# Attention and feed-forward phase rescheduled unit by unit, with every engine held to written order

A Trainium2 kernel in Tile, reviewed for correctness before it was run.

## The reference

~~~python
import numpy as np
import jax
import jax.numpy as jnp
def _softmax(x, axis=-1):
    return jax.nn.softmax(x, axis=axis)
def _gelu(x):
    return jax.nn.gelu(x, approximate=True)
def _silu(x):
    return jax.nn.silu(x)
def _sigmoid(x):
    return jax.nn.sigmoid(x)
def _layernorm(x, axis=-1, eps=1e-05):
    m = jnp.mean(x, axis=axis, keepdims=True)
    v = jnp.var(x, axis=axis, keepdims=True)
    return (x - m) / jnp.sqrt(v + eps)
def _scatter_add(tgt, idx, src, axis=0):
    return tgt.at[idx].add(src)
def _segment_sum(src, seg, n):
    return jax.ops.segment_sum(src, seg, n)
kernel_name = 'mk_decoder_postln_d1_seqx_r4_1e8efe'
def setup_inputs(seed: int=0):
    np.random.seed(seed)
    _w = jnp.asarray
    def _rec_inputs():
        import jax
        import jax.numpy as jnp
        _rk = jax.random.key(seed)
        x = 7.22e-05 + 1 * jax.random.normal(jax.random.fold_in(_rk, 1), (16, 112, 1024), jnp.float32)
        _lenS = 112 - jax.random.randint(jax.random.fold_in(_rk, 7), (16,), 0, max(1, 112 // 4) + 1, jnp.int32)
        _lenS2 = 375 - jax.random.randint(jax.random.fold_in(_rk, 8), (16,), 0, max(1, 375 // 4) + 1, jnp.int32)
        _ctx_4096P = jax.random.normal(jax.random.fold_in(_rk, 11), (16, 16, 1024), jnp.float32)
        _ctx_4096c = jax.random.dirichlet(jax.random.fold_in(_rk, 511), 0.3 * jnp.ones((16,), jnp.float32), (16, 375))
        _ctx_4096t = jnp.einsum('bsk,bkd->bsd', _ctx_4096c, _ctx_4096P)
        _ctx_4096t = _ctx_4096t * jax.lax.rsqrt(jnp.mean(jnp.square(_ctx_4096t)) + 1e-12) * 0.953939
        ctx_4096 = 4.13588e-05 + 0.999923 * (_ctx_4096t + 0.3 * jax.random.normal(jax.random.fold_in(_rk, 611), (16, 375, 1024), jnp.float32))
        return (x, ctx_4096)
    x, ctx_4096 = _rec_inputs()
    def _L0_attn_setup():
        import jax, jax.numpy as jnp
        import numpy as np
        K_FACTOR = 0.5
        key = jax.random.key(seed)
        k1, k2, k3, k4 = jax.random.split(key, 4)
        B, S, H, I = (1, 512, 1024, 2752)
        x = jax.random.normal(k1, (B, S, H), dtype=jnp.float32)
        w_gate = jax.random.normal(k2, (I, H), dtype=jnp.float32) * 0.02
        w_up = jax.random.normal(k3, (I, H), dtype=jnp.float32) * 0.02
        w_down = jax.random.normal(k4, (H, I), dtype=jnp.float32) * 0.02
        return {'x': x, 'w_gate': w_gate, 'w_up': w_up, 'w_down': w_down}
    _L0_attn_all = _L0_attn_setup()
    _L0_attn_in = {k: v for k, v in _L0_attn_all.items() if k in ('w_gate', 'w_up', 'w_down')}
    del _L0_attn_all
    def _L0_xattn_setup():
        import jax, jax.numpy as jnp
        import numpy as np
        DIM = 1024
        NUM_HEADS = 32
        NUM_KV_HEADS = 8
        HEAD_DIM = DIM // NUM_HEADS
        KV_DIM = DIM // (NUM_HEADS // NUM_KV_HEADS)
        B, S = (1, 512)
        key = jax.random.key(seed)
        ks = jax.random.split(key, 7)
        w_scale = DIM ** (-0.5)
        return {'query': jax.random.normal(ks[0], (B, S, DIM), jnp.float32), 'key': jax.random.normal(ks[1], (B, S, DIM), jnp.float32), 'value': jax.random.normal(ks[2], (B, S, DIM), jnp.float32), 'Wq': jax.random.normal(ks[3], (DIM, DIM), jnp.float32) * w_scale, 'Wk': jax.random.normal(ks[4], (DIM, KV_DIM), jnp.float32) * w_scale, 'Wv': jax.random.normal(ks[5], (DIM, KV_DIM), jnp.float32) * w_scale, 'Wo': jax.random.normal(ks[6], (DIM, DIM), jnp.float32) * w_scale}
    _L0_xattn_all = _L0_xattn_setup()
    _L0_xattn_in = {k: v for k, v in _L0_xattn_all.items() if k in ('Wq', 'Wk', 'Wv', 'Wo')}
    del _L0_xattn_all
    def _L0_ffn_setup():
        import jax, jax.numpy as jnp
        import numpy as np
        IN_FEATURES = 1024
        OUT_FEATURES = 1024
        GROUP_SIZE = 128
        PACKED_COLS = IN_FEATURES // 8
        GROUP_COUNT = IN_FEATURES // GROUP_SIZE
        def _dequantize(qweight, qscale, qzeros):
            out_f, packed_cols = qweight.shape
            in_f = packed_cols * 8
            shifts = jnp.arange(0, 32, 4, dtype=jnp.int32)
            w_int = (qweight[:, :, None] >> shifts & 15).reshape(out_f, in_f).astype(jnp.float32)
            w_int = w_int[:, :IN_FEATURES]
            gids = jnp.arange(IN_FEATURES, dtype=jnp.int32) // GROUP_SIZE
            scales = qscale[gids].T
            zeros = qzeros[gids].astype(jnp.float32).T
            return (w_int - zeros) * scales
        key = jax.random.key(seed)
        k1, k2, k3, k4 = jax.random.split(key, 4)
        x = jax.random.normal(k1, (4, 512, IN_FEATURES), dtype=jnp.float32)
        qweight = jax.random.randint(k2, (OUT_FEATURES, PACKED_COLS), jnp.iinfo(jnp.int32).min, jnp.iinfo(jnp.int32).max, dtype=jnp.int32)
        qscale = (jax.random.uniform(k3, (GROUP_COUNT, OUT_FEATURES), dtype=jnp.float32) + 0.5) * 0.01
        qzeros = jax.random.randint(k4, (GROUP_COUNT, OUT_FEATURES), 0, 16, dtype=jnp.int32)
        return {'x': x, 'qweight': qweight, 'qscale': qscale, 'qzeros': qzeros}
    _L0_ffn_all = _L0_ffn_setup()
    _L0_ffn_in = {k: v for k, v in _L0_ffn_all.items() if k in ('qweight', 'qscale', 'qzeros')}
    del _L0_ffn_all
    return {'x': x, 'ctx_4096': ctx_4096, 'L0_attn_w_gate': _L0_attn_in['w_gate'], 'L0_attn_w_up': _L0_attn_in['w_up'], 'L0_attn_w_down': _L0_attn_in['w_down'], 'L0_xattn_Wq': _L0_xattn_in['Wq'], 'L0_xattn_Wk': _L0_xattn_in['Wk'], 'L0_xattn_Wv': _L0_xattn_in['Wv'], 'L0_xattn_Wo': _L0_xattn_in['Wo'], 'L0_ffn_qweight': _L0_ffn_in['qweight'], 'L0_ffn_qscale': _L0_ffn_in['qscale'], 'L0_ffn_qzeros': _L0_ffn_in['qzeros']}
def reference(x, ctx_4096, L0_attn_w_gate, L0_attn_w_up, L0_attn_w_down, L0_xattn_Wq, L0_xattn_Wk, L0_xattn_Wv, L0_xattn_Wo, L0_ffn_qweight, L0_ffn_qscale, L0_ffn_qzeros):
    import jax
    import jax.numpy as jnp
    def _L0_attn_ref(x, w_gate, w_up, w_down):
        import jax, jax.numpy as jnp
        import numpy as np
        K_FACTOR = 0.5
        s = jax.nn.silu(jnp.einsum('bsh,ih->bsi', x, w_gate))
        B, S, I = s.shape
        k = int(K_FACTOR * I)
        _, idx = jax.lax.top_k(-jnp.abs(s), k)
        flat = s.reshape(B * S, I)
        rows = jnp.arange(B * S)[:, None]
        flat = flat.at[rows, idx.reshape(B * S, k)].set(0.0)
        s = flat.reshape(B, S, I)
        s = s * jnp.einsum('bsh,ih->bsi', x, w_up)
        return jnp.einsum('bsi,hi->bsh', s, w_down)
    def _L0_xattn_ref(query, key, value, Wq, Wk, Wv, Wo):
        import jax, jax.numpy as jnp
        import numpy as np
        DIM = 1024
        NUM_HEADS = 32
        NUM_KV_HEADS = 8
        HEAD_DIM = DIM // NUM_HEADS
        KV_DIM = DIM // (NUM_HEADS // NUM_KV_HEADS)
        B, S = (1, 512)
        b, sq, _ = query.shape
        _, sk, _ = key.shape
        rep = NUM_HEADS // NUM_KV_HEADS
        q = (query @ Wq).reshape(b, sq, NUM_HEADS, HEAD_DIM).transpose(0, 2, 1, 3)
        k = (key @ Wk).reshape(b, sk, NUM_KV_HEADS, HEAD_DIM).transpose(0, 2, 1, 3)
        v = (value @ Wv).reshape(b, sk, NUM_KV_HEADS, HEAD_DIM).transpose(0, 2, 1, 3)
        k = jnp.repeat(k, rep, axis=1)
        v = jnp.repeat(v, rep, axis=1)
        scale = HEAD_DIM ** (-0.5)
        scores = jnp.einsum('bhqd,bhkd->bhqk', q, k) * scale
        probs = jax.nn.softmax(scores, axis=-1)
        out = jnp.einsum('bhqk,bhkd->bhqd', probs, v)
        out = out.transpose(0, 2, 1, 3).reshape(b, sq, DIM)
        return out @ Wo
    def _L0_ffn_ref(x, qweight, qscale, qzeros):
        import jax, jax.numpy as jnp
        import numpy as np
        IN_FEATURES = 1024
        OUT_FEATURES = 1024
        GROUP_SIZE = 128
        PACKED_COLS = IN_FEATURES // 8
        GROUP_COUNT = IN_FEATURES // GROUP_SIZE
        def _dequantize(qweight, qscale, qzeros):
            out_f, packed_cols = qweight.shape
            in_f = packed_cols * 8
            shifts = jnp.arange(0, 32, 4, dtype=jnp.int32)
            w_int = (qweight[:, :, None] >> shifts & 15).reshape(out_f, in_f).astype(jnp.float32)
            w_int = w_int[:, :IN_FEATURES]
            gids = jnp.arange(IN_FEATURES, dtype=jnp.int32) // GROUP_SIZE
            scales = qscale[gids].T
            zeros = qzeros[gids].astype(jnp.float32).T
            return (w_int - zeros) * scales
        w = _dequantize(qweight, qscale, qzeros).astype(jnp.bfloat16)
        y = jnp.einsum('bsi,oi->bso', x.astype(jnp.bfloat16), w)
        return y.astype(x.dtype)
    x = _layernorm(x + _L0_attn_ref(x, L0_attn_w_gate, L0_attn_w_up, L0_attn_w_down), axis=-1)
    x = _layernorm(x + _L0_xattn_ref(x, ctx_4096, ctx_4096, L0_xattn_Wq, L0_xattn_Wk, L0_xattn_Wv, L0_xattn_Wo), axis=-1)
    x = _layernorm(x + _L0_ffn_ref(x, L0_ffn_qweight, L0_ffn_qscale, L0_ffn_qzeros), axis=-1)
    return x
_drawn_inputs = setup_inputs
def setup_inputs(seed=0):
    import zlib
    import numpy as np
    out = dict(_drawn_inputs(seed))
    spreads = {}
    factors = {}
    for name, (base, spread) in spreads.items():
        noise = np.random.default_rng([zlib.crc32(name.encode()), seed]).standard_normal(out[name].shape)
        drawn = base * np.exp(spread * noise) if base else spread * noise
        out[name] = jnp.asarray(drawn.astype(out[name].dtype))
    for name, factor in factors.items():
        out[name] = (out[name] * factor).astype(out[name].dtype)
    return out
~~~

## The kernel before

This version passed the check below.

~~~python
from collections import deque
from contextlib import ExitStack, contextmanager
import concourse.bass as bass
import concourse.tile as tile
from concourse import mybir
from concourse.bass import ds, ts
from concourse.masks import make_identity
from concourse._compat import with_exitstack
F32 = mybir.dt.float32
BF16 = mybir.dt.bfloat16
I32 = mybir.dt.int32
U16 = mybir.dt.uint16
U8 = mybir.dt.uint8
I8 = mybir.dt.int8
AF = mybir.ActivationFunctionType
ALU = mybir.AluOpType
AX = mybir.AxisListType
PSUM = bass.MemoryType.PSUM
DRAM = bass.MemoryType.DRAM
P = 128
B, S, D = 16, 112, 1024
NT = B * S
TT = NT // P
KC = D // P
FF = 2752
TOPK = FF // 2
SK = 375
KP, NKP = 125, 3
NH, NKV, HD = 32, 8, 32
REP = NH // NKV
KVD = NKV * HD
GB = 2
GT = GB * S
NG = 8
EPS = 1e-5
SCALE = HD ** (-0.5)
GATE_CHUNKS = [(0, 464), (464, 464), (928, 456), (1384, 456), (1840, 456), (2296, 456)]
UP_CHUNKS = [(0, 512), (512, 512), (1024, 512), (1536, 512), (2048, 384), (2432, 320)]
FK = -(-FF // P)
NV = 928
NA = FF - NV
PIECES = 4
def layer_norm(nc, pool, y, out, negh):
    n = y.shape[0]
    st = pool.tile([P, 2, 6], F32, tag="ln_st", name="ln_st")
    mv = pool.tile([P, 2], F32, tag="ln_mv", name="ln_mv")
    rstd = pool.tile([P, 1], F32, tag="ln_rstd", name="ln_rstd")
    for i in range(2):
        nc.vector.bn_stats(st[:n, i, :], y[:, ts(i, D // 2)])
    nc.vector.bn_aggr(mv[:n], st[:n].rearrange("p a b -> p (a b)"))
    nc.vector.tensor_scalar(rstd[:n], mv[:n, 1:2], EPS, None, ALU.add)
    nc.gpsimd.tensor_tensor(rstd[:n], rstd[:n], negh[:n], ALU.pow)
    nc.vector.tensor_scalar(out, y, mv[:n, 0:1], rstd[:n], ALU.subtract, ALU.mult)
@contextmanager
def as_written(nc, tc):
    block = nc.cur_bb.bb
    first = len(block.instructions)
    yield
    last = {}
    for ins in block.instructions[first:]:
        if ins.engine in last:
            tc.add_manual_dep(
                ins, last[ins.engine].name,
                mybir.DependencyInfo(mybir.DependencyClass.NoSync, mybir.DependencyReason.DATA),
                reason="as written",
            )
        last[ins.engine] = ins
def gates_keys_up(nc, tc, ident, xT, wg, wu, wd, ctxT, wk, wv, s_d, m_d, hT_d, k_d, v_d, left):
    io_ctx, ps_ctx, kv_ctx, search_ctx, w_ctx = (ExitStack() for _ in range(5))
    io = io_ctx.enter_context(tc.tile_pool(name="g_io", bufs=2, side="right"))
    ps_g = ps_ctx.enter_context(tc.tile_pool(name="ps_g", bufs=6, space=PSUM))
    ps_t = ps_ctx.enter_context(tc.tile_pool(name="ps_t", bufs=2, space=PSUM))
    kvp = kv_ctx.enter_context(tc.tile_pool(name="g_kv", bufs=1, side="left"))
    work = search_ctx.enter_context(tc.tile_pool(name="g_work", bufs=1, side="left"))
    rows = search_ctx.enter_context(tc.tile_pool(name="g_rows", bufs=3, side="left"))
    small = search_ctx.enter_context(tc.tile_pool(name="g_small", bufs=3, side="left"))
    wpool = w_ctx.enter_context(tc.tile_pool(name="g_w", bufs=1, side="right"))
    one = work.tile([P, 1], I32, tag="one", name="one")
    nc.vector.memset(one, 1)
    unit = work.tile([P, 1], BF16, tag="unit", name="unit")
    nc.vector.memset(unit, 1.0)
    wg_sb = wpool.tile([P, KC, FF], F32, tag="wg", name="wg_sb")
    wk_sb = kvp.tile([P, KC, KVD], F32, tag="wk", name="wk_sb")
    wv_sb = kvp.tile([P, KC, KVD], F32, tag="wv", name="wv_sb")
    xts, acts = {}, {}
    def load_x(t, why):
        xts[t] = io.tile([P, KC, P], F32, tag="xT", name=f"{why}xT_{t}")
        nc.sync.dma_start(xts[t], xT[t])
    def gate_chunk(t, c):
        off, w = GATE_CHUNKS[c]
        if c == 0 and t + 1 < TT:
            load_x(t + 1, "g")
        pg = ps_g.tile([P, 512], F32, tag="pg", name=f"pg_{t}_{c}")
        for kc in range(KC):
            nc.tensor.matmul(
                pg[:, :w], xts[t][:, kc, :], wg_sb[:, kc, ds(off, w)],
                start=(kc == 0), stop=(kc == KC - 1),
            )
        def evacuate():
            s = io.tile([P, 512], F32, tag="s", name=f"s_{t}_{c}", bufs=4)
            nc.scalar.activation(s[:, :w], pg[:, :w], AF.Sigmoid)
            nc.vector.tensor_mul(s[:, :w], s[:, :w], pg[:, :w])
            nc.gpsimd.dma_start(s_d[t][:, ds(off, w)], s[:, :w])
        return evacuate
    ctxs = {}
    def load_ctx(b):
        ctxs[b] = kvp.tile([P, KC, SK], F32, tag="ctx", name=f"ctx_{b}", bufs=2)
        nc.sync.dma_start(ctxs[b], ctxT[b])
    def kv_unit(b, u):
        if u == 0 and b + 1 < B:
            load_ctx(b + 1)
        if u == 2 and b % 2 and b // 2 < len(UP_CHUNKS):
            off, w = UP_CHUNKS[b // 2]
            nc.sync.dma_start(wu_sb[0][:, :, ds(off, w)], wu[:, :, ds(off, w)])
        c = ctxs[b]
        pk = ps_g.tile([P, 512], F32, tag="pg", name=f"pk_{b}_{u}")
        if u < 2:
            n, w, to = P, SK, k_d[b, :, u, :]
            for kc in range(KC):
                nc.tensor.matmul(
                    pk[:, :SK], wk_sb[:, kc, ts(u, P)], c[:, kc, :],
                    start=(kc == 0), stop=(kc == KC - 1),
                )
        else:
            n, w, to = KP, KVD, v_d[b, :, u - 2, :]
            for kc in range(KC):
                nc.tensor.matmul(
                    pk[:KP, :KVD], c[:, kc, ts(u - 2, KP)], wv_sb[:, kc, :],
                    start=(kc == 0), stop=(kc == KC - 1),
                )
        def evacuate():
            o = kvp.tile([P, SK], F32, tag="kv", name=f"kv_{b}_{u}", bufs=2)
            nc.scalar.copy(o[:n, :w], pk[:n, :w])
            nc.gpsimd.dma_start(to, o[:n, :w])
        return evacuate
    ups = [(t, c) for t in range(TT) for c in range(len(UP_CHUNKS))]
    sm, turned = {}, {}
    def load_up(n):
        if n >= len(ups):
            return
        t, c = ups[n]
        off, w = UP_CHUNKS[c]
        if c == 0:
            load_x(t, "u")
        s = io.tile([P, 512], F32, tag="s", name=f"us_{t}_{c}", bufs=4)
        m = io.tile([P, 512], BF16, tag="um", name=f"um_{t}_{c}", bufs=2)
        nc.sync.dma_start(s[:, :w], s_d[t][:, ds(off, w)])
        nc.sync.dma_start(m[:, :w], m_d[t][:, ds(off, w)])
        nc.gpsimd.tensor_tensor(s[:, :w], s[:, :w], m[:, :w], ALU.mult)
        sm[t, c] = s
    def up_chunk(n):
        t, c = ups[n]
        off, w = UP_CHUNKS[c]
        if n == 0:
            load_up(0)
        load_up(n + 1)
        pu = ps_g.tile([P, 512], F32, tag="pg", name=f"pu_{t}_{c}")
        for kc in range(KC):
            nc.tensor.matmul(
                pu[:, :w], xts[t][:, kc, :], wu_sb[0][:, kc, ds(off, w)],
                start=(kc == 0), stop=(kc == KC - 1),
            )
        def evacuate():
            s = sm[t, c]
            nc.vector.tensor_mul(s[:, :w], s[:, :w], pu[:, :w])
        return evacuate
    def turn(n):
        t, c = ups[n]
        off, w = UP_CHUNKS[c]
        h = sm.pop((t, c))
        k0, nk = off // P, -(-w // P)
        pt = ps_t.tile([P, 4, P], F32, tag="pt", name=f"pt_{t}_{c}")
        hT = io.tile([P, 4, P], F32, tag="hT", name=f"hT_{t}_{c}", bufs=2)
        for k in range(nk):
            r = min(P, w - k * P)
            nc.tensor.transpose(pt[:r, k, :], h[:, ds(k * P, r)], ident)
        whole = w // P
        nc.scalar.copy(hT[:, :whole, :], pt[:, :whole, :])
        nc.gpsimd.dma_start(hT_d[t][:, k0 : k0 + whole, :], hT[:, :whole, :])
        if nk > whole:
            r = w % P
            nc.scalar.copy(hT[:r, whole, :], pt[:r, whole, :])
            nc.gpsimd.dma_start(hT_d[t][:r, k0 + whole, :], hT[:r, whole, :])
    state = {}
    def load_row(t):
        acts[t] = rows.tile([P, FF], F32, tag="a", name=f"a_{t}")
        nc.sync.dma_start(acts[t], s_d[t])
    def start(t):
        nc.scalar.activation(acts[t], acts[t], AF.Abs)
        st = {k: small.tile([P, 1], F32, tag=k, name=f"{k}_{t}") for k in ("nlt", "sgn")}
        for k in ("cand", "next", "rej"):
            st[k] = small.tile([P, 1], I32, tag=k, name=f"{k}_{t}")
        nc.vector.memset(st["cand"].bitcast(F32), 2.0)
        state[t] = st
    def count(t, bit):
        st, a = state[t], acts[t]
        cand = st["cand"].bitcast(F32)
        jv = work.tile([P, NV], U8, tag="jv", name=f"jv_{t}")
        ja = work.tile([P, NA], I8, tag="ja", name=f"ja_{t}")
        nc.scalar.activation(
            ja, a[:, NV:], AF.Sign, bias=cand, scale=-1.0, accum_out=st["sgn"]
        )
        nc.vector.tensor_scalar(
            jv, a[:, :NV], cand, -(TOPK - 1 - NA / 2), ALU.is_lt, ALU.add, accum_out=st["nlt"]
        )
        nc.vector.tensor_scalar(st["next"], st["cand"], (1 << bit) >> 1, None, ALU.bitwise_xor)
    def update(t, bit):
        st = state[t]
        nc.vector.tensor_scalar(st["rej"], st["nlt"], -2.0, st["sgn"], ALU.mult, ALU.is_lt)
        nc.vector.tensor_scalar(
            st["cand"], st["rej"], bit, st["next"], ALU.logical_shift_left, ALU.bitwise_xor
        )
    def finish(t):
        st, a = state.pop(t), acts.pop(t)
        e = work.tile([P, FF], BF16, tag="e", name=f"e_{t}")
        c = work.tile([P, FF], U16, tag="c", name=f"c_{t}")
        m = work.tile([P, FF], BF16, tag="m", name=f"m_{t}")
        late = c.bitcast(BF16)
        for k in ("p", "over", "left"):
            st[k] = small.tile([P, 1], F32, tag=k, name=f"{k}_{t}")
        cand = st["cand"].bitcast(F32)
        n = FF // PIECES
        def value():
            nc.vector.tensor_copy(st["p"], cand)
            nc.vector.tensor_tensor(st["cand"], st["p"].bitcast(I32), one, ALU.add)
            nc.vector.tensor_scalar(m, a, cand, None, ALU.is_lt, ALU.add, accum_out=st["nlt"])
            nc.vector.tensor_scalar(
                st["sgn"], st["nlt"], float(TOPK - 1), cand, ALU.is_le, ALU.mult
            )
            nc.vector.tensor_scalar(st["over"], st["nlt"], float(TOPK - 1), None, ALU.is_gt)
            nc.vector.tensor_scalar(st["left"], st["nlt"], -1.0, float(TOPK), ALU.mult, ALU.add)
            nc.vector.tensor_max(st["p"], st["p"], st["sgn"])
        def equal():
            nc.vector.tensor_scalar(e, a, st["p"], None, ALU.is_equal)
        def above():
            nc.vector.tensor_scalar(m, a, st["p"], None, ALU.is_gt)
        def rank(i):
            at = ts(i, n)
            nc.vector.tensor_tensor_scan(
                c[:, at], unit.to_broadcast([P, n]), e[:, at],
                c[:, i * n - 1 : i * n] if i else 0.0, ALU.mult, ALU.add,
            )
        def behind_left():
            nc.vector.tensor_scalar(
                st["left"], c[:, FF - 1 :], st["over"], st["left"], ALU.mult, ALU.add
            )
            nc.vector.tensor_scalar(late, c, st["left"], None, ALU.is_gt)
        def mask(i):
            at = ts(i, n)
            nc.gpsimd.tensor_tensor(e[:, at], e[:, at], late[:, at], ALU.mult)
            nc.gpsimd.tensor_tensor(m[:, at], m[:, at], e[:, at], ALU.add)
            if i == PIECES - 1:
                nc.gpsimd.dma_start(m_d[t], m)
                found.add(t)
        pieces.extend([value, equal, above])
        pieces.extend(lambda i=i: rank(i) for i in range(PIECES))
        pieces.append(behind_left)
        pieces.extend(lambda i=i: mask(i) for i in range(PIECES))
    wu_sb = []
    def swap():
        w_ctx.close()
        wpool = w_ctx.enter_context(tc.tile_pool(name="u_w", bufs=1, side="right"))
        wu_sb.append(wpool.tile([P, KC, FF], F32, tag="wu", name="wu_sb"))
    stream = deque()
    for t in range(TT):
        for c in range(len(GATE_CHUNKS)):
            stream.append((GATE_CHUNKS[c][1], lambda t=t, c=c: gate_chunk(t, c)))
        if t == TT - 2:
            stream.append((0, lambda: load_ctx(0)))
    stream.append((0, swap))
    for b in range(B):
        for u in range(2 + NKP):
            stream.append((SK if u < 2 else KVD, lambda b=b, u=u: kv_unit(b, u)))
    for n, (t, c) in enumerate(ups):
        stream.append((UP_CHUNKS[c][1] * 1.07, lambda n=n: up_chunk(n)))
    found, pieces = set(), deque()
    behind, to_turn = deque(), deque()
    def blocked():
        t = next((t for t in range(TT) if t not in found), None)
        return 0 if t is None else len(UP_CHUNKS) * (TT - t) + 1
    def settle(keep):
        while len(behind) > keep:
            evacuate, n = behind.popleft()
            evacuate()
            if n is not None:
                to_turn.append(n)
    def emit():
        at = len(ups) - len(stream)
        w, what = stream.popleft()
        while len(to_turn) > 1:
            turn(to_turn.popleft())
        evacuate = what()
        if evacuate:
            behind.append((evacuate, at if at >= 0 else None))
            settle(1)
        return w
    load_x(0, "g")
    for off, w in GATE_CHUNKS:
        for k in ([ts(i, 2) for i in range(KC // 2)] if off == 0 else [slice(0, KC)]):
            nc.sync.dma_start(wg_sb[:, k, ds(off, w)], wg[:, k, ds(off, w)])
    nc.sync.dma_start(wk_sb, wk)
    nc.sync.dma_start(wv_sb, wv)
    for _ in range(2 * len(GATE_CHUNKS) + 1):
        emit()
    half = 16
    ends = len(UP_CHUNKS) + PIECES + 1
    share = sum(w for w, _ in list(stream)[:-ends]) / (2 * half * TT)
    load_row(0)
    due = 0.0
    def beside():
        nonlocal due
        due += share
        if pieces:
            pieces.popleft()()
        while due > 0 and len(stream) > blocked():
            due -= emit()
    for j in range(TT + 1):
        new, old = (j if j < TT else None), (j - 1 if j else None)
        if new is not None:
            start(new)
        for i in range(half):
            bit_n, bit_o = 30 - i, 30 - half - i
            if new is not None:
                count(new, bit_n)
            if old is not None and i:
                update(old, bit_o + 1)
            if new is not None:
                beside()
            if old is not None and bit_o >= 0:
                count(old, bit_o)
            if new is not None:
                update(new, bit_n)
            if old is not None:
                beside()
            if i == 3 * half // 4 and j + 1 < TT:
                load_row(j + 1)
        if old is not None:
            finish(old)
    while pieces:
        pieces.popleft()()
        if len(pieces) % 2 and len(stream) > blocked():
            emit()
    search_ctx.close()
    kv_ctx.close()
    down = left.enter_context(tc.tile_pool(name="d_w", bufs=1, side="left"))
    wd_sb = down.tile([P, FK, D], F32, tag="wd", name="wd_sb")
    full = FF // P
    for k0 in range(0, full, 7):
        nc.scalar.dma_start(
            wd_sb[:, k0 : k0 + 7, :],
            wd[ds(k0 * P, 7 * P), :].rearrange("(c p) h -> p c h", p=P),
        )
    nc.scalar.dma_start(wd_sb[: FF % P, full, :], wd[ds(full * P, FF % P), :])
    while stream:
        emit()
    settle(0)
    while to_turn:
        turn(to_turn.popleft())
    w_ctx.close()
    io_ctx.close()
    ps_ctx.close()
    return wd_sb
def down_and_norm(nc, tc, negh, x, hT_d, wd_sb, x1_d, beside):
    with ExitStack() as ctx:
        ld = ctx.enter_context(tc.tile_pool(name="d_ld", bufs=2, side="right"))
        small = ctx.enter_context(tc.tile_pool(name="d_small", bufs=2, side="right"))
        ps_dn = ctx.enter_context(tc.tile_pool(name="ps_dn", bufs=4, space=PSUM))
        loaded = {}
        def load(t):
            hT = ld.tile([P, FK, P], F32, tag="hT", name=f"dhT_{t}")
            nc.sync.dma_start(hT[:, : FF // P, :], hT_d[t][:, : FF // P, :])
            nc.sync.dma_start(hT[: FF % P, FF // P, :], hT_d[t][: FF % P, FF // P, :])
            y = ld.tile([P, D], F32, tag="y", name=f"y_{t}", bufs=3)
            nc.sync.dma_start(y, x[ts(t, P), :])
            loaded[t] = hT, y
        load(0)
        for t in range(TT):
            if t + 1 < TT:
                load(t + 1)
            hT, y = loaded.pop(t)
            for i in range(2):
                pd = ps_dn.tile([P, 512], F32, tag="pd", name=f"pd_{t}_{i}")
                for k in range(FK):
                    r = min(P, FF - k * P)
                    nc.tensor.matmul(
                        pd, hT[:r, k, :], wd_sb[:r, k, ts(i, 512)],
                        start=(k == 0), stop=(k == FK - 1),
                    )
                nc.vector.tensor_add(y[:, ts(i, 512)], y[:, ts(i, 512)], pd)
            layer_norm(nc, small, y, y, negh)
            nc.gpsimd.dma_start(x1_d[ts(t, P), :], y)
            if beside:
                beside.popleft()()
def unpack_steps(nc, pool, w_sb, qw, qs, qz):
    w, n = D // 8, P // NG
    def step(i):
        q = pool.tile([P, w], I32, tag="q", name=f"q_{i}")
        zi = pool.tile([P, w], I32, tag="zi", name=f"zi_{i}")
        sc = pool.tile([P, w], F32, tag="sc", name=f"sc_{i}")
        nc.gpsimd.dma_start(q, qw[:, ts(i, w)])
        for g in range(NG):
            nc.gpsimd.dma_start(zi[ts(g, n), :], qz[g : g + 1, ts(i, w)].to_broadcast([n, w]))
            nc.gpsimd.dma_start(sc[ts(g, n), :], qs[g : g + 1, ts(i, w)].to_broadcast([n, w]))
        zf = pool.tile([P, w], F32, tag="zf", name=f"zf_{i}")
        nc.vector.tensor_copy(zf, zi)
        for j in range(8):
            b = pool.tile([P, w], I32, tag="b", name=f"b_{i}_{j}")
            f = pool.tile([P, w], F32, tag="f", name=f"f_{i}_{j}")
            nc.vector.tensor_scalar(b, q, 4 * j, 15, ALU.logical_shift_right, ALU.bitwise_and)
            nc.vector.tensor_tensor(f, b, zf, ALU.subtract)
            nc.vector.tensor_tensor(w_sb[:, j, ts(i, w)], f, sc, ALU.mult)
    return [lambda i=i: step(i) for i in range(8)]
class Queries:
    def __init__(self, nc, tc, ctx, ident, x1_d, wq_sb):
        self.nc, self.ident, self.x1_d, self.wq_sb = nc, ident, x1_d, wq_sb
        self.pool = ctx.enter_context(tc.tile_pool(name="q_work", bufs=1, side="right"))
        self.ps = ctx.enter_context(tc.tile_pool(name="ps", bufs=3, space=PSUM))
        self.x1T, self.qT = {}, {}
    def rows(self, g, bb):
        nc = self.nc
        if bb == 0:
            self.x1T[g] = self.pool.tile([P, KC, GT], F32, tag="x1T", name=f"x1T_{g}")
            self.qT[g] = self.pool.tile([P, KC, GT], F32, tag="qT", name=f"qT_{g}", bufs=2)
        xr = self.pool.tile([S, D], F32, tag="xr", name=f"xr_{g}_{bb}")
        nc.sync.dma_start(xr, self.x1_d[ds((g * GB + bb) * S, S), :])
        for k0 in range(0, KC, 4):
            pt = self.ps.tile([P, 4, S], F32, tag="ps", name=f"xrT_{g}_{bb}_{k0}")
            for k in range(4):
                nc.tensor.transpose(pt[:, k, :], xr[:, ts(k0 + k, P)], self.ident[:S, :S])
            nc.scalar.copy(self.x1T[g][:, k0 : k0 + 4, ts(bb, S)], pt)
    def chunk(self, g, mc):
        nc = self.nc
        pq = self.ps.tile([P, 512], F32, tag="ps", name=f"pq_{g}_{mc}")
        for kc in range(KC):
            nc.tensor.matmul(
                pq[:, :GT], self.wq_sb[:, kc, ts(mc, P)], self.x1T[g][:, kc, :],
                start=(kc == 0), stop=(kc == KC - 1),
            )
        nc.scalar.mul(self.qT[g][:, mc, :], pq[:, :GT], SCALE)
    def steps(self, g):
        return [lambda bb=bb: self.rows(g, bb) for bb in range(GB)] + [
            lambda mc=mc: self.chunk(g, mc) for mc in range(KC)
        ]
def attention_and_ffn(nc, tc, ident, ident_b, negh, x1_d, k_d, v_d, queries, wf_sb, wo, out):
    with ExitStack() as ctx:
        const = ctx.enter_context(tc.tile_pool(name="a_const", bufs=1))
        wo_sb = const.tile([P, KC, D], F32, tag="wo", name="wo_sb")
        ld = ctx.enter_context(tc.tile_pool(name="a_ld", bufs=2))
        work = ctx.enter_context(tc.tile_pool(name="a_work", bufs=2))
        small = ctx.enter_context(tc.tile_pool(name="a_small", bufs=3))
        ps = queries.ps
        ps_s = ctx.enter_context(tc.tile_pool(name="ps_s", bufs=1, space=PSUM))
        ps_o = ctx.enter_context(tc.tile_pool(name="ps_o", bufs=1, space=PSUM))
        batch, aTs = {}, {}
        def load_batch(b):
            kt = ld.tile([P, 2, SK], F32, tag="kT", name=f"kT_{b}")
            vt = ld.tile([KP, NKP, KVD], F32, tag="v", name=f"v_{b}")
            nc.sync.dma_start(kt, k_d[b])
            nc.sync.dma_start(vt, v_d[b])
            batch[b] = (kt, vt)
        def scores(b, c, r):
            kt = batch[b][0]
            q = queries.qT[b // GB]
            pr = work.tile([S, 4, SK], F32, tag="pr", name=f"pr_{b}_{c}_{r}", bufs=3)
            nmax = small.tile([S, 4], F32, tag="nmax", name=f"nmax_{b}_{c}_{r}", bufs=4)
            sums = small.tile([S, 4], F32, tag="sums", name=f"sums_{b}_{c}_{r}", bufs=4)
            sc = ps_s.tile([S, 4, 512], F32, tag="sc", name=f"sc_{b}_{c}_{r}")
            for i in range(4):
                nc.tensor.matmul(
                    sc[:, i, :SK], q[ts(i, HD), c * REP + r, ds((b % GB) * S, S)],
                    kt[ts(i, HD), c, :], start=True, stop=True,
                )
            for h in range(2):
                nc.vector.tensor_reduce(
                    nmax[:, ts(h, 2)], sc[:, ts(h, 2), :SK], AX.X, ALU.max, negate=True
                )
            for i in range(4):
                nc.scalar.activation(
                    pr[:, i, :], sc[:, i, :SK], AF.Exp, bias=nmax[:, i : i + 1],
                    accum_out=sums[:, i : i + 1],
                )
            return pr, sums
        def normalize(b, c, r, pr, sums):
            nc.vector.reciprocal(sums, sums)
            nc.gpsimd.tensor_tensor(
                pr, pr, sums.unsqueeze(2).to_broadcast([S, 4, SK]), ALU.mult
            )
            return pr
        tps = {}
        def probs_t(b, c, r, pr):
            if r == 0:
                tps[b, c] = work.tile(
                    [KP, NKP, 4, REP, S], F32, tag="tp", name=f"tp_{b}_{c}"
                )
            tp = tps[b, c]
            for k in range(NKP):
                pt = ps.tile([P, 4, S], F32, tag="ps", name=f"pt_{b}_{c}_{r}_{k}")
                for i in range(4):
                    nc.tensor.transpose(pt[:KP, i, :], pr[:, i, ts(k, KP)], ident[:S, :S])
                if k == 1:
                    nc.scalar.copy(tp[:, k, :, r, :], pt[:KP])
                else:
                    nc.vector.tensor_copy(tp[:, k, :, r, :], pt[:KP])
        def values(b, c):
            _, vt = batch[b]
            tp = tps.pop((b, c))
            o = ps_o.tile([P, REP, S], F32, tag="po", name=f"po_{b}_{c}")
            for k in range(NKP):
                for i in range(4):
                    nc.tensor.matmul(
                        o[ts(i, HD)], vt[:, k, ts(4 * c + i, HD)], tp[:, k, i],
                        start=(k == 0), stop=(k == NKP - 1),
                    )
            at = b * S
            while at < (b + 1) * S:
                t = at // P
                n = min((t + 1) * P, (b + 1) * S) - at
                if t not in aTs:
                    aTs[t] = work.tile([P, 2, REP, P], F32, tag="aT", name=f"aT_{t}")
                nc.scalar.copy(aTs[t][:, c, :, ds(at % P, n)], o[:, :, ds(at - b * S, n)])
                at += n
        def tail_steps(t):
            aT = aTs.pop(t)
            st = {}
            xt = ld.tile([P, D], F32, tag="x1", name=f"x1_{t}")
            nc.sync.dma_start(xt, x1_d[ts(t, P), :])
            def project(i, h):
                if h == 0:
                    st["pp"] = ps.tile([P, 512], F32, tag="ps", name=f"pp_{t}_{i}")
                for r in range(REP):
                    nc.tensor.matmul(
                        st["pp"], aT[:, h, r, :], wo_sb[:, h * REP + r, ts(i, 512)],
                        start=(h == 0 and r == 0), stop=(h == 1 and r == REP - 1),
                    )
                if h == 1:
                    nc.vector.tensor_add(xt[:, ts(i, 512)], xt[:, ts(i, 512)], st["pp"])
                if h == 1 and i == 1:
                    layer_norm(nc, small, xt, xt, negh)
                    st["xb"] = work.tile([P, D], BF16, tag="xb", name=f"xb_{t}", bufs=1)
                    nc.vector.tensor_copy(st["xb"], xt)
            def x2_t():
                st["x2T"] = work.tile([P, 8, P], BF16, tag="x2T", name=f"x2T_{t}")
                pt = ps.tile([P, 8, P], BF16, tag="ps", name=f"px2_{t}")
                by_place = st["xb"].rearrange("t (p j) -> t j p", j=8)
                for j in range(8):
                    nc.tensor.transpose(pt[:, j, :], by_place[:, j, :], ident_b)
                nc.scalar.copy(st["x2T"], pt)
            def packed(i):
                pf = ps.tile([P, 512], F32, tag="ps", name=f"pf_{t}_{i}")
                for j in range(8):
                    nc.tensor.matmul(
                        pf, st["x2T"][:, j, :], wf_sb[:, j, ts(i, 512)],
                        start=(j == 0), stop=(j == 7),
                    )
                yb = work.tile([P, 512], BF16, tag="yb", name=f"yb_{t}_{i}")
                nc.scalar.copy(yb, pf)
                nc.vector.tensor_add(xt[:, ts(i, 512)], xt[:, ts(i, 512)], yb)
                if i == 1:
                    layer_norm(nc, small, xt, xt, negh)
                    nc.sync.dma_start(out[ts(t, P), :], xt)
            return [lambda i=i, h=h: project(i, h) for i in range(2) for h in range(2)] + [
                x2_t, lambda: packed(0), lambda: packed(1),
            ]
        units = [(b, c, r) for b in range(B) for c in range(2) for r in range(REP)]
        n_units = len(units)
        per_group = n_units // (B // GB)
        load_batch(0)
        for step in queries.steps(0):
            step()
        by_head = wo.rearrange("p (c i) n -> p i c n", i=4)
        by_rep = wo_sb.rearrange("p (c r) n -> p r c n", r=REP)
        for i in range(4):
            for r in range(REP):
                nc.sync.dma_start(by_rep[ts(i, HD), r], by_head[ts(r, HD), i])
        beside, ahead = deque(), deque()
        n_ahead = GB + KC
        prs = {}
        done = 0
        for n in range(n_units + 4):
            if 0 <= n - 1 < n_units:
                prs[n - 1] = normalize(*units[n - 1], *prs[n - 1])
            if n < n_units:
                b, c, r = units[n]
                if n % per_group == 0 and b // GB + 1 < B // GB:
                    ahead = deque(queries.steps(b // GB + 1))
                if (c, r) == (1, 0) and b + 1 < B:
                    load_batch(b + 1)
                prs[n] = scores(b, c, r)
            if beside:
                beside.popleft()()
            if 0 <= n - 2 < n_units:
                probs_t(*units[n - 2], prs.pop(n - 2))
            rest = max(0, per_group - 2 - n % per_group)
            while len(ahead) * (per_group - 1) > rest * n_ahead:
                ahead.popleft()()
            if 0 <= n - 3 < n_units:
                b, c, r = units[n - 3]
                if r == REP - 1:
                    values(b, c)
                    while c == 1 and (done + 1) * P <= (b + 1) * S:
                        beside.extend(tail_steps(done))
                        done += 1
        while beside:
            beside.popleft()()
@with_exitstack
def kernel_body(
    ctx: ExitStack,
    tc: tile.TileContext,
    x: bass.AP,
    xT: bass.AP,
    ctxT: bass.AP,
    wg: bass.AP,
    wu: bass.AP,
    wd: bass.AP,
    wq: bass.AP,
    wk: bass.AP,
    wv: bass.AP,
    wo: bass.AP,
    qw: bass.AP,
    qs: bass.AP,
    qz: bass.AP,
    out: bass.AP,
):
    nc = tc.nc
    const = ctx.enter_context(tc.tile_pool(name="const", bufs=1))
    dram = ctx.enter_context(tc.tile_pool(name="dram", bufs=1, space=DRAM))
    ident = const.tile([P, P], F32, tag="ident", name="ident")
    make_identity(nc, ident)
    ident_b = const.tile([P, P], BF16, tag="ident_b", name="ident_b")
    nc.vector.tensor_copy(ident_b, ident)
    negh = const.tile([P, 1], F32, tag="negh", name="negh")
    nc.gpsimd.memset(negh, -0.5)
    s_d = [dram.tile([P, FF], F32, tag=f"s{t}", name=f"s_d{t}") for t in range(TT)]
    m_d = [dram.tile([P, FF], BF16, tag=f"m{t}", name=f"m_d{t}") for t in range(TT)]
    k_d = dram.tile([B, P, 2, SK], F32, tag="k", name="k_d")
    v_d = dram.tile([B, KP, NKP, KVD], F32, tag="v", name="v_d")
    x1_d = dram.tile([NT, D], F32, tag="x1", name="x1_d")
    hT_d = [dram.tile([P, FK, P], F32, tag=f"h{t}", name=f"hT_d{t}") for t in range(TT)]
    with ExitStack() as left:
        with as_written(nc, tc):
            wd_sb = gates_keys_up(
                nc, tc, ident, xT, wg, wu, wd, ctxT, wk, wv, s_d, m_d, hT_d, k_d, v_d, left
            )
        a_w = ctx.enter_context(tc.tile_pool(name="a_w", bufs=1, side="right"))
        wq_sb = a_w.tile([P, KC, D], F32, tag="wq", name="wq_sb")
        wf_sb = a_w.tile([P, 8, D], BF16, tag="wf", name="wf_sb")
        queries = Queries(nc, tc, ctx, ident, x1_d, wq_sb)
        with tc.tile_pool(name="q", bufs=2, side="right") as q_pool:
            beside = deque([lambda: None, lambda: None])
            beside.extend(unpack_steps(nc, q_pool, wf_sb, qw, qs, qz))
            beside.extend(
                lambda i=i: nc.sync.dma_start(wq_sb[:, :, ts(i, D // 4)], wq[:, :, ts(i, D // 4)])
                for i in range(4)
            )
            down_and_norm(nc, tc, negh, x, hT_d, wd_sb, x1_d, beside)
    attention_and_ffn(nc, tc, ident, ident_b, negh, x1_d, k_d, v_d, queries, wf_sb, wo, out)
def _lay_out(i):
    import numpy as np
    def rows(w):
        return w.reshape(KC, P, -1).transpose(1, 0, 2)
    i = {k: np.asarray(v) for k, v in i.items()}
    x = i["x"].reshape(NT, D)
    wq = i["L0_xattn_Wq"].reshape(D, 2, 4, REP, HD).transpose(0, 1, 3, 2, 4).reshape(D, D)
    return {
        "x": x,
        "xT": x.reshape(TT, P, KC, P).transpose(0, 3, 2, 1),
        "ctxT": i["ctx_4096"].reshape(B, SK, KC, P).transpose(0, 3, 2, 1),
        "wg": rows(i["L0_attn_w_gate"].T),
        "wu": rows(i["L0_attn_w_up"].T),
        "wd": i["L0_attn_w_down"].T,
        "wq": rows(wq),
        "wk": rows(i["L0_xattn_Wk"]),
        "wv": rows(i["L0_xattn_Wv"]),
        "wo": rows(i["L0_xattn_Wo"]),
        "qw": i["L0_ffn_qweight"].T,
        "qs": i["L0_ffn_qscale"],
        "qz": i["L0_ffn_qzeros"],
    }
def kernel(**inputs):
    import numpy as _np
    import concourse.bacc as _bacc
    import concourse.tile as _tile
    from concourse import mybir as _mybir
    from concourse.bass_utils import run_bass_kernel_spmd as _run
    nc = _bacc.Bacc("TRN2", target_bir_lowering=False, num_devices=1)
    arrays, args = {}, []
    for name, a in _lay_out(inputs).items():
        a = _np.ascontiguousarray(a)
        arrays[f"in_{name}_dram"] = a
        args.append(nc.dram_tensor(f"in_{name}_dram", a.shape, _mybir.dt.from_np(a.dtype), kind="ExternalInput").ap())
    args.append(nc.dram_tensor("out_0_dram", (NT, D), F32, kind="ExternalOutput").ap())
    with _tile.TileContext(nc) as tc:
        kernel_body(tc, *args)
    r = _run(nc, [arrays], core_ids=[0])
    return r.results[0]["out_0_dram"].reshape(B, S, D)
~~~

## The change

The attention/FFN phase now runs under `as_written`, so each engine issues its instructions in the order the code gives them. The author hand-spreads the work over the 128 score units: `values` is split into three k steps, the output projection into four 256-column pieces, and layer norm into statistics and application. Each trip takes one heavy side piece, either a query chunk or a tail piece, and the light tail steps follow at fixed later trips. Some evacuations move from ScalarE to VectorE, and buffer counts are adjusted to fit SBUF.

~~~diff
--- before.py
+++ after.py
@@ -40,8 +40,10 @@
 NV = 928
 NA = FF - NV
 PIECES = 4
 def layer_norm(nc, pool, y, out, negh):
+    norm_apply(nc, y, out, *norm_stats(nc, pool, y, negh))
+def norm_stats(nc, pool, y, negh):
     n = y.shape[0]
     st = pool.tile([P, 2, 6], F32, tag="ln_st", name="ln_st")
     mv = pool.tile([P, 2], F32, tag="ln_mv", name="ln_mv")
     rstd = pool.tile([P, 1], F32, tag="ln_rstd", name="ln_rstd")
@@ -49,9 +51,11 @@
         nc.vector.bn_stats(st[:n, i, :], y[:, ts(i, D // 2)])
     nc.vector.bn_aggr(mv[:n], st[:n].rearrange("p a b -> p (a b)"))
     nc.vector.tensor_scalar(rstd[:n], mv[:n, 1:2], EPS, None, ALU.add)
     nc.gpsimd.tensor_tensor(rstd[:n], rstd[:n], negh[:n], ALU.pow)
-    nc.vector.tensor_scalar(out, y, mv[:n, 0:1], rstd[:n], ALU.subtract, ALU.mult)
+    return mv[:n, 0:1], rstd[:n]
+def norm_apply(nc, y, out, mean, rstd):
+    nc.vector.tensor_scalar(out, y, mean, rstd, ALU.subtract, ALU.mult)
 @contextmanager
 def as_written(nc, tc):
     block = nc.cur_bb.bb
     first = len(block.instructions)
@@ -435,13 +439,9 @@
             nc.tensor.matmul(
                 pq[:, :GT], self.wq_sb[:, kc, ts(mc, P)], self.x1T[g][:, kc, :],
                 start=(kc == 0), stop=(kc == KC - 1),
             )
-        nc.scalar.mul(self.qT[g][:, mc, :], pq[:, :GT], SCALE)
-    def steps(self, g):
-        return [lambda bb=bb: self.rows(g, bb) for bb in range(GB)] + [
-            lambda mc=mc: self.chunk(g, mc) for mc in range(KC)
-        ]
+        nc.vector.tensor_scalar(self.qT[g][:, mc, :], pq[:, :GT], SCALE, None, ALU.mult)
 def attention_and_ffn(nc, tc, ident, ident_b, negh, x1_d, k_d, v_d, queries, wf_sb, wo, out):
     with ExitStack() as ctx:
         const = ctx.enter_context(tc.tile_pool(name="a_const", bufs=1))
         wo_sb = const.tile([P, KC, D], F32, tag="wo", name="wo_sb")
@@ -461,9 +461,9 @@
         def scores(b, c, r):
             kt = batch[b][0]
             q = queries.qT[b // GB]
             pr = work.tile([S, 4, SK], F32, tag="pr", name=f"pr_{b}_{c}_{r}", bufs=3)
-            nmax = small.tile([S, 4], F32, tag="nmax", name=f"nmax_{b}_{c}_{r}", bufs=4)
+            nmax = small.tile([S, 4], F32, tag="nmax", name=f"nmax_{b}_{c}_{r}", bufs=2)
             sums = small.tile([S, 4], F32, tag="sums", name=f"sums_{b}_{c}_{r}", bufs=4)
             sc = ps_s.tile([S, 4, 512], F32, tag="sc", name=f"sc_{b}_{c}_{r}")
             for i in range(4):
                 nc.tensor.matmul(
@@ -500,109 +500,145 @@
                 if k == 1:
                     nc.scalar.copy(tp[:, k, :, r, :], pt[:KP])
                 else:
                     nc.vector.tensor_copy(tp[:, k, :, r, :], pt[:KP])
-        def values(b, c):
+        sums_o = {}
+        def values(b, c, k):
             _, vt = batch[b]
-            tp = tps.pop((b, c))
-            o = ps_o.tile([P, REP, S], F32, tag="po", name=f"po_{b}_{c}")
-            for k in range(NKP):
-                for i in range(4):
-                    nc.tensor.matmul(
-                        o[ts(i, HD)], vt[:, k, ts(4 * c + i, HD)], tp[:, k, i],
-                        start=(k == 0), stop=(k == NKP - 1),
-                    )
+            tp = tps[b, c]
+            if k == 0:
+                sums_o[b, c] = ps_o.tile([P, REP, S], F32, tag="po", name=f"po_{b}_{c}")
+            o = sums_o[b, c]
+            for i in range(4):
+                nc.tensor.matmul(
+                    o[ts(i, HD)], vt[:, k, ts(4 * c + i, HD)], tp[:, k, i],
+                    start=(k == 0), stop=(k == NKP - 1),
+                )
+            if k < NKP - 1:
+                return
+            del tps[b, c], sums_o[b, c]
             at = b * S
             while at < (b + 1) * S:
                 t = at // P
                 n = min((t + 1) * P, (b + 1) * S) - at
                 if t not in aTs:
-                    aTs[t] = work.tile([P, 2, REP, P], F32, tag="aT", name=f"aT_{t}")
+                    aTs[t] = work.tile([P, 2, REP, P], F32, tag="aT", name=f"aT_{t}", bufs=3)
                 nc.scalar.copy(aTs[t][:, c, :, ds(at % P, n)], o[:, :, ds(at - b * S, n)])
                 at += n
-        def tail_steps(t):
-            aT = aTs.pop(t)
-            st = {}
-            xt = ld.tile([P, D], F32, tag="x1", name=f"x1_{t}")
-            nc.sync.dma_start(xt, x1_d[ts(t, P), :])
-            def project(i, h):
-                if h == 0:
-                    st["pp"] = ps.tile([P, 512], F32, tag="ps", name=f"pp_{t}_{i}")
-                for r in range(REP):
-                    nc.tensor.matmul(
-                        st["pp"], aT[:, h, r, :], wo_sb[:, h * REP + r, ts(i, 512)],
-                        start=(h == 0 and r == 0), stop=(h == 1 and r == REP - 1),
-                    )
-                if h == 1:
-                    nc.vector.tensor_add(xt[:, ts(i, 512)], xt[:, ts(i, 512)], st["pp"])
-                if h == 1 and i == 1:
-                    layer_norm(nc, small, xt, xt, negh)
-                    st["xb"] = work.tile([P, D], BF16, tag="xb", name=f"xb_{t}", bufs=1)
-                    nc.vector.tensor_copy(st["xb"], xt)
-            def x2_t():
-                st["x2T"] = work.tile([P, 8, P], BF16, tag="x2T", name=f"x2T_{t}")
-                pt = ps.tile([P, 8, P], BF16, tag="ps", name=f"px2_{t}")
-                by_place = st["xb"].rearrange("t (p j) -> t j p", j=8)
+        class Tail:
+            def __init__(self, t):
+                self.t = t
+                self.xt = ld.tile([P, D], F32, tag="x1", name=f"x1_{t}", bufs=3)
+                nc.sync.dma_start(self.xt, x1_d[ts(t, P), :])
+            def project(self, i):
+                aT = aTs[self.t]
+                pp = ps.tile([P, 512], F32, tag="ps", name=f"pp_{self.t}_{i}")
+                for h in range(2):
+                    for r in range(REP):
+                        nc.tensor.matmul(
+                            pp[:, :256], aT[:, h, r, :], wo_sb[:, h * REP + r, ts(i, 256)],
+                            start=(h == 0 and r == 0), stop=(h == 1 and r == REP - 1),
+                        )
+                x = self.xt[:, ts(i, 256)]
+                nc.vector.tensor_add(x, x, pp[:, :256])
+                if i == 3:
+                    del aTs[self.t]
+            def stats(self):
+                self.norm = norm_stats(nc, small, self.xt, negh)
+            def normed(self):
+                norm_apply(nc, self.xt, self.xt, *self.norm)
+                self.xb = work.tile([P, D], BF16, tag="xb", name=f"xb_{self.t}", bufs=1)
+                nc.vector.tensor_copy(self.xb, self.xt)
+            def turn(self):
+                self.x2T = work.tile([P, 8, P], BF16, tag="x2T", name=f"x2T_{self.t}", bufs=1)
+                pt = ps.tile([P, 8, P], BF16, tag="ps", name=f"px2_{self.t}")
+                by_place = self.xb.rearrange("t (p j) -> t j p", j=8)
                 for j in range(8):
                     nc.tensor.transpose(pt[:, j, :], by_place[:, j, :], ident_b)
-                nc.scalar.copy(st["x2T"], pt)
-            def packed(i):
-                pf = ps.tile([P, 512], F32, tag="ps", name=f"pf_{t}_{i}")
-                for j in range(8):
-                    nc.tensor.matmul(
-                        pf, st["x2T"][:, j, :], wf_sb[:, j, ts(i, 512)],
-                        start=(j == 0), stop=(j == 7),
-                    )
-                yb = work.tile([P, 512], BF16, tag="yb", name=f"yb_{t}_{i}")
-                nc.scalar.copy(yb, pf)
-                nc.vector.tensor_add(xt[:, ts(i, 512)], xt[:, ts(i, 512)], yb)
-                if i == 1:
-                    layer_norm(nc, small, xt, xt, negh)
-                    nc.sync.dma_start(out[ts(t, P), :], xt)
-            return [lambda i=i, h=h: project(i, h) for i in range(2) for h in range(2)] + [
-                x2_t, lambda: packed(0), lambda: packed(1),
-            ]
+                nc.scalar.copy(self.x2T, pt)
+            def packed(self):
+                for i in range(2):
+                    pf = ps.tile([P, 512], F32, tag="ps", name=f"pf_{self.t}_{i}")
+                    for j in range(8):
+                        nc.tensor.matmul(
+                            pf, self.x2T[:, j, :], wf_sb[:, j, ts(i, 512)],
+                            start=(j == 0), stop=(j == 7),
+                        )
+                    yb = work.tile([P, 512], BF16, tag="yb", name=f"yb_{self.t}_{i}")
+                    nc.vector.tensor_copy(yb, pf)
+                    x = self.xt[:, ts(i, 512)]
+                    nc.gpsimd.tensor_tensor(x, x, yb, ALU.add)
+            def store(self):
+                norm_apply(nc, self.xt, self.xt, *self.norm)
+                nc.sync.dma_start(out[ts(self.t, P), :], self.xt)
         units = [(b, c, r) for b in range(B) for c in range(2) for r in range(REP)]
         n_units = len(units)
         per_group = n_units // (B // GB)
         load_batch(0)
-        for step in queries.steps(0):
-            step()
+        for bb in range(GB):
+            queries.rows(0, bb)
+        for mc in range(KC):
+            queries.chunk(0, mc)
         by_head = wo.rearrange("p (c i) n -> p i c n", i=4)
         by_rep = wo_sb.rearrange("p (c r) n -> p r c n", r=REP)
         for i in range(4):
             for r in range(REP):
                 nc.sync.dma_start(by_rep[ts(i, HD), r], by_head[ts(r, HD), i])
-        beside, ahead = deque(), deque()
-        n_ahead = GB + KC
+        asked, behind, light = deque(), deque(), {}
         prs = {}
         done = 0
-        for n in range(n_units + 4):
-            if 0 <= n - 1 < n_units:
-                prs[n - 1] = normalize(*units[n - 1], *prs[n - 1])
+        def at(n, step):
+            light.setdefault(n, []).append(step)
+        def piece(n):
+            i = next((i for i, (first, *_) in enumerate(behind) if first <= n), None)
+            if i is None:
+                return False
+            _, tail, part = behind[i]
+            del behind[i]
+            if part < 4:
+                tail.project(part)
+                if part == 3:
+                    at(n + 1, tail.stats)
+                    at(n + 2, tail.normed)
+                    at(n + 3, tail.turn)
+                    behind.appendleft((n + 4, tail, 4))
+            else:
+                tail.packed()
+                at(n + 1, tail.stats)
+                at(n + 2, tail.store)
+            return True
+        n = 0
+        while n < n_units + 3 + NKP or behind or light:
             if n < n_units:
                 b, c, r = units[n]
-                if n % per_group == 0 and b // GB + 1 < B // GB:
-                    ahead = deque(queries.steps(b // GB + 1))
+                u = n % per_group
+                if u == 0 and b // GB + 1 < B // GB:
+                    asked = deque(range(KC))
                 if (c, r) == (1, 0) and b + 1 < B:
                     load_batch(b + 1)
                 prs[n] = scores(b, c, r)
-            if beside:
-                beside.popleft()()
+            if 0 <= n - 1 < n_units:
+                prs[n - 1] = normalize(*units[n - 1], *prs[n - 1])
+            if n < n_units and asked and u > 1 and len(asked) * 2 > per_group - 1 - u:
+                queries.chunk(b // GB + 1, asked.popleft())
+            elif not piece(n) and n < n_units and asked and u > 1:
+                queries.chunk(b // GB + 1, asked.popleft())
             if 0 <= n - 2 < n_units:
                 probs_t(*units[n - 2], prs.pop(n - 2))
-            rest = max(0, per_group - 2 - n % per_group)
-            while len(ahead) * (per_group - 1) > rest * n_ahead:
-                ahead.popleft()()
-            if 0 <= n - 3 < n_units:
-                b, c, r = units[n - 3]
-                if r == REP - 1:
-                    values(b, c)
-                    while c == 1 and (done + 1) * P <= (b + 1) * S:
-                        beside.extend(tail_steps(done))
+            for k in range(NKP):
+                m = n - 3 - k
+                if 0 <= m < n_units and units[m][2] == REP - 1:
+                    values(*units[m][:2], k)
+                    b_m, c_m, _ = units[m]
+                    while k == NKP - 1 and c_m == 1 and (done + 1) * P <= (b_m + 1) * S:
+                        tail = Tail(done)
+                        behind.extend((n + 1, tail, i) for i in range(4))
                         done += 1
-        while beside:
-            beside.popleft()()
+            if n < n_units and asked and u < GB:
+                queries.rows(b // GB + 1, u)
+            for step in light.pop(n, []):
+                step()
+            n += 1
 @with_exitstack
 def kernel_body(
     ctx: ExitStack,
     tc: tile.TileContext,
@@ -652,9 +688,10 @@
                 lambda i=i: nc.sync.dma_start(wq_sb[:, :, ts(i, D // 4)], wq[:, :, ts(i, D // 4)])
                 for i in range(4)
             )
             down_and_norm(nc, tc, negh, x, hT_d, wd_sb, x1_d, beside)
-    attention_and_ffn(nc, tc, ident, ident_b, negh, x1_d, k_d, v_d, queries, wf_sb, wo, out)
+    with as_written(nc, tc):
+        attention_and_ffn(nc, tc, ident, ident_b, negh, x1_d, k_d, v_d, queries, wf_sb, wo, out)
 def _lay_out(i):
     import numpy as np
     def rows(w):
         return w.reshape(KC, P, -1).transpose(1, 0, 2)
~~~

## The check

The check is the build for the chip, then a run in the instruction-level simulator with its race detector on. The run must end, and the outputs must be finite and agree with the reference within bounds. The ways it can end:

A. it passes
B. a data race: two accesses to the same memory (SBUF, PSUM or DRAM) that nothing orders, a PSUM bank conflict among them
C. a semaphore race: a wait that different increments can meet, or an increment or clear that is not ordered with a wait and can change what the wait sees
D. deadlock or hang: instructions wait on each other for ever, whether the build finds the cycle, the simulator stops, or the run times out
E. NaN or inf turns up in an output or on the way
F. wrong values: finite, but they differ from the reference by more than the check allows
G. a read of memory that was never written or still holds another tile's data, or an access out of bounds
H. the build refuses the kernel: no space, an operand or instruction that the hardware rules do not allow, or a check of the builder such as low-precision accumulation
I. the chip stops the program with an error

## The review, before the run

The main risk is slot reuse under a fixed order. With `as_written`, an instruction waiting for a slot stops everything later on its engine. So each tile's last reader must be reachable without passing the engine that waits.

**Tiles whose lifetimes fit**
- `pr` (3 slots): written at trip n, last read by `probs_t` at n+2.
- `sums` (4 slots) lives two trips. `nmax` (2 slots) dies within `scores`.
- `tp` (2 slots): pair j is first written at 4j+2 and last read at 4j+8. Its slot is wanted again at 4j+10.
- `po` (1 slot): busy from 4j+6 to 4j+8, next used at 4j+10. The four accumulation groups lie in separate quadrants, so each `start` clears only its own bits.
- `v` (2 slots): `load_batch(b+2)` at 8b+12 precedes `values(b,1,2)` in the same trip. Only SP waits, and PE reaches that read without it.
- `x1T`, `qT` and `xr`: chunks start at u=2, after `rows` at u=0 and u=1.
- `x1` (3 slots), `xb` and `x2T` (1 each): every store, `turn` or `packed` precedes the next tile's first write.
- PSUM: 3 + 4 + 1 = 8 banks.
- SBUF: about 212,800 bytes of about 208 KiB usable, which is tight.

**Numerics.** The arithmetic is unchanged. The residual still uses normalized `xt`, and `yb` is still bf16. Splitting the columns into 256 keeps the contraction order.

**`aT` (`bufs=3`), the place that deserves the least trust**
- `aT_t` is first written by the ScalarE copy in `values(b, 0, 2)`, at trip 8b+8. Its last reader is `project(3)`.
- The piece slots are limited. With `len(asked) * 2 > per_group - 1 - u`, chunks take u=2,3,4,6,8,10,12,14 once pieces are waiting. That leaves u=0,1,5,7,9,11,13,15.
- Two tails per group need ten pieces and get eight slots, so a backlog grows. Batch 8 completes no token tile, which gives only partial relief.

Tracing `piece` from the first tail (trip 20) puts `project(3)` at:

| tile | trip |
|---|---|
| t0 | 27 |
| t1 | 37 |
| t2 | 47 |
| t3 | 57 |
| t4 | 65 |
| t5 | 77 |
| t6 | 87 |
| t7 | 96 |
| t8 | 107 |

Compare the first writes that reuse these slots:
- `aT_3` at 32, `aT_4` at 40 and `aT_5` at 48 are safe.
- `aT_6` at 56 is one trip before t3's last read at 57. It survives: `scores(57)` needs only the exponentials of trip 56, which ScalarE issued before the waiting copy.
- `aT_7` at 72, `aT_8` at 80 and `aT_9` at 88 are safe. `aT_10` at 96 follows t7's projection in the same trip.
- `aT_11` at 104 is not safe. Batch 12 covers tokens 1344–1455, so its second copy opens tile 11. Slots 8, 9 and 10 are all live. Tile 8 still has `project(2)` at 105 and `project(3)` at 107; the slots between go to `packed` of t7 (101) and to forced chunks.

The cycle then closes:
1. ScalarE's copy into `aT_11` at trip 104 waits for `aT_8`, so for TensorE's `project(3)` at trip 107.
2. In TensorE order that projection follows the matmuls of `scores(106)`.
3. `sc` has one slot (`ps_s`, `bufs=1`), so `scores(106)` waits for the exponentials of `scores(105)`.
4. Those exponentials follow the blocked copy in ScalarE order.

No line breaks this cycle. Without `as_written`, the scheduler could have issued `project(3)` ahead of later scores; here it cannot. The slot deadlock should show when the kernel is built, before any value is computed.

**Other letters.** Tile places semaphores for all cross-engine data. No tile is read before its writer. `del aTs[self.t]` happens after the last token copy for that tile. The SBUF margin leaves a small chance of a space refusal.

Chances: A 7%, B 1%, C 1%, D 82%, E 0.5%, F 1.5%, G 1%, H 5.5%, I 0.5%.

Forecast: D.

## The result

The version deadlocked.

~~~text
DeadlockException: Deadlock detected!
Tile v_14_15080 (needed by I-15082, InstDMACopy from kernel.py::459) is waiting for a slot of tag 'v' of pool 'a_ld' (bufs=2); all of that tag's slots are held by v_12_14212, v_13_14665.
Tile aT_11_14935 (needed by I-14936, InstTensorCopy from kernel.py::525) is waiting for a slot of tag 'aT' of pool 'a_work' (bufs=3); all of that tag's slots are held by aT_10_14468, aT_8_13575, aT_9_14031.
Tile sc_13_0_2_14984 (needed by I-14985, InstMatmult from kernel.py::469) is waiting for a slot of tag 'sc' of pool 'ps_s' (bufs=1); all of that tag's slots are held by sc_13_0_1_14940.
If the tiles on a line above must be live at the same time, raise bufs= for their tag or give some of them another tag.
  line 729, in kernel: with _tile.TileContext(nc) as tc:
~~~

## The repair

A later version passed the same check. Against the failing version:

~~~diff
--- before.py
+++ after.py
@@ -627,6 +627,8 @@
             for k in range(NKP):
                 m = n - 3 - k
                 if 0 <= m < n_units and units[m][2] == REP - 1:
+                    while k == NKP - 1 and ((units[m][0] + 1) * S - 1) // P - 3 in aTs:
+                        piece(n)
                     values(*units[m][:2], k)
                     b_m, c_m, _ = units[m]
                     while k == NKP - 1 and c_m == 1 and (done + 1) * P <= (b_m + 1) * S:
~~~

## Why

**The lines.** The copy `nc.scalar.copy(aTs[t][:, c, :, ds(at % P, n)], o[:, :, ds(at - b * S, n)])` gives an `aT` tile its slot. The tag has `bufs=3`. A slot is freed only after the tile's last reader, the `project(3)` matmuls. `piece` decides when those are written, and the forced-chunk test `len(asked) * 2 > per_group - 1 - u` takes precedence over it. `as_written` then chains each engine's instructions in code order.

**The backlog.** While pieces are waiting, chunks take u = 2, 3, 4, 6, 8, 10, 12 and 14, which leaves eight piece trips per group of 16. A group that completes two token tiles needs ten pieces (four `project` and one `packed` each). Following `piece` from trip 21 puts tile 8's four projections at trips 97, 103, 105 and 107.

**The collision.** Batch 12 covers tokens 1344 to 1455, so it ends in tile 11, which starts at token 1408. Unit (12, 0, 3) is number 99, and its k = 2 step runs at trip 99 + 5 = 104. The second copy of that step is the first write of `aT_11`. Tiles 8, 9 and 10 hold all three slots, as the message lists them.

**The cycle, in code order:**
1. Trip 104: ScalarE's copy into `aT_11` (I-14936) waits for the `aT_8` slot.
2. Trip 105: unit (13, 0, 1) is number 105. Its score matmuls can run, because the exponentials of unit 104 come before the blocked copy. Its own exponentials, the last readers of `sc_13_0_1`, come after that copy on ScalarE.
3. Trip 106: the matmuls into `sc_13_0_2` (I-14985) wait for the single `sc` slot, held by `sc_13_0_1`.
4. Trip 107: `project(3)` of tile 8, the last reader of `aT_8`, follows those matmuls on TensorE.

ScalarE therefore waits for step 4, TensorE at step 3 waits for ScalarE, and both engines keep written order.

**The `v_14` line of the message.** `v_14` is loaded at trip 108, unit (13, 1, 0), and waits for `v_12`. The last reads of `v_12` are the `values(12, 1, k)` matmuls at trips 106 to 108, behind the blocked scores on TensorE. This wait follows from the cycle and is not a link in it.

**Why tile 11 is the first to fail.** At trip 56 the copy into `aT_6` was written one trip before `project(3)` of tile 3 at trip 57. That did not close a cycle: from ScalarE, `scores(57)` needs only the exponentials of trip 56, which precede the copy.

**The repair.** Before the k = 2 step, it computes the last token tile that the batch touches. While the tile three below it is still in `aTs`, it calls `piece(n)`. For batch 12 this is (13·112 − 1)//128 − 3 = 8. `del aTs[self.t]` after part 3 ends the loop, so `project(3)` of tile 8 is now written ahead of the copy into `aT_11`. The loop also fires at trip 56 for tile 3. That moves later pieces forward, so at trip 104 only `project(3)` of tile 8 is left to pull.

In code order the old reader of an `aT` slot then stands before the new writer. This is a cure: no check is switched off, and `bufs=3`, `ps_s` and `as_written` stay as they were. The repair has no other lines.

**Not settled.** Whether the failing version would build without `as_written` was not run. The earlier version passed without it around this phase and with two `aT` slots, but it also scheduled the tails differently. A larger `bufs` for `aT` was not run either. The message does not show whether a further cycle lay beyond trip 104.

## On a chip

The build stops on the cycle, so no program reaches a chip. The same orders and slot waits on the chip would hang, not give wrong numbers: the Trainium skill's tensor-engine page has ScalarE as strict FIFO and matmuls in program order, and its page on debugging hangs names an unsatisfiable set of dependencies as a cause.

## The review in hindsight

The forecast was right, and so was the mechanism. The deciding step was to stop comparing lifetimes in general and follow `piece` trip by trip, which gave 107 for tile 8's `project(3)` against a first write of `aT_11` at 104. The tool names the predicted tiles: `aT_11` waiting on 8, 9 and 10, and `sc_13_0_2`, unit 106, waiting on `sc_13_0_1`, unit 105.

Equally important, the review did not treat every late reader as a deadlock. It passed `aT_6` because "`scores(57)` needs only the exponentials of trip 56", which separates a one-trip lag from a three-trip lag under a single `sc` slot.

Its remark on `v`, "Only SP waits, and PE reaches that read without it", also fits: `v_14` appears in the message only as a consequence of the cycle.

One sentence goes further than the evidence: "Without `as_written`, the scheduler could have issued `project(3)` ahead of later scores". It is plausible, but no run shows it.

## What to carry to other kernels

When a change pins every engine to written order, check each rotating tile: the last reader of the tile whose slot is reused should stand before the new tile's first write in code order. If it stands later, check whether the reader's engine can get there without needing the engine that waits. When a quota spreads the reading work over trips, compare demand with free trips per period; here ten pieces met eight trips, and the deficit first closed a cycle at trip 104. A small lag can be harmless and a slightly larger one fatal, so follow the schedule to its last trips.
